# A change to a kernel

A Trainium2 kernel in Tile for eight cores. Each change is traced through the code before it is run; then its result is given, and at the end why.

## The inputs

From the reference program:

~~~python
kernel_name = 'mk_prb_d1_jaxref_r8_8ea115'
_drawn_inputs = setup_float32
def setup_float32(seed: int=0):
    np.random.seed(seed)
    _w = jnp.asarray
    def _L0_attn_setup():
        import jax, jax.numpy as jnp
        import numpy as np
        N_EMBD = 128
        N_HEAD = 16
        HEAD_DIM = N_EMBD // N_HEAD
        LATENT_DIM = N_EMBD // 2
        B, T = (4, 256)
        key = jax.random.key(0)
        ks = jax.random.split(key, 5)
        def init(k, fan_in, fan_out):
            bound = 1.0 / np.sqrt(fan_in)
            return jax.random.uniform(k, (fan_in, fan_out), jnp.float32, -bound, bound)
        return {'x': jax.random.normal(ks[0], (B, T, N_EMBD), jnp.float32), 'Wc_down': init(ks[1], N_EMBD, LATENT_DIM), 'Wq_up': init(ks[2], LATENT_DIM, N_EMBD), 'Wkv_up': init(ks[3], LATENT_DIM, 2 * HEAD_DIM), 'Wc_proj': init(ks[4], N_EMBD, N_EMBD)}
    _L0_attn_in = _L0_attn_setup()
    def _L0_ffn_setup():
        import jax, jax.numpy as jnp
        import numpy as np
        B, S, D, F, E, NS, K = (2, 128, 128, 512, 8, 8, 2)
        FS = F // NS
        key = jax.random.key(0)
        ks = jax.random.split(key, 8)
        scale = 0.02
        return {'hidden_states': jax.random.normal(ks[0], (B, S, D), jnp.float32), 'gate_W': jax.random.normal(ks[1], (E, D), jnp.float32) * scale, 'w1_e': jax.random.normal(ks[2], (E, D, F), jnp.float32) * scale, 'w3_e': jax.random.normal(ks[3], (E, D, F), jnp.float32) * scale, 'w2_e': jax.random.normal(ks[4], (E, F, D), jnp.float32) * scale, 'w1_s': jax.random.normal(ks[5], (NS, D, FS), jnp.float32) * scale, 'w3_s': jax.random.normal(ks[6], (NS, D, FS), jnp.float32) * scale, 'w2_s': jax.random.normal(ks[7], (NS, FS, D), jnp.float32) * scale}
    _L0_ffn_in = _L0_ffn_setup()
    _d = {'L0_attn_x': _L0_attn_in['x'], 'L0_attn_Wc_down': _L0_attn_in['Wc_down'], 'L0_attn_Wq_up': _L0_attn_in['Wq_up'], 'L0_attn_Wkv_up': _L0_attn_in['Wkv_up'], 'L0_attn_Wc_proj': _L0_attn_in['Wc_proj'], 'L0_ffn_gate_W': _L0_ffn_in['gate_W'], 'L0_ffn_w1_e': _L0_ffn_in['w1_e'], 'L0_ffn_w3_e': _L0_ffn_in['w3_e'], 'L0_ffn_w2_e': _L0_ffn_in['w2_e'], 'L0_ffn_w1_s': _L0_ffn_in['w1_s'], 'L0_ffn_w3_s': _L0_ffn_in['w3_s'], 'L0_ffn_w2_s': _L0_ffn_in['w2_s']}
    _x0 = _d['L0_attn_x']
    _d['L0_attn_x'] = jax.random.normal(jax.random.fold_in(jax.random.key(0), 1), (8, 512, 128), dtype=_x0.dtype)
    del _x0
    return _d
def setup_float32(seed=0):
    import zlib
    import numpy as np
    out = dict(_drawn_inputs(seed))
    spreads = {}
    factors = {'L0_attn_Wc_down': 2.803,
     'L0_attn_Wq_up': 8.0,
     'L0_attn_Wkv_up': 2.872,
     'L0_attn_Wc_proj': 2.883,
     'L0_ffn_gate_W': 8.0,
     'L0_ffn_w1_e': 8.0,
     'L0_ffn_w3_e': 8.0,
     'L0_ffn_w2_e': 8.0,
     'L0_ffn_w1_s': 8.0,
     'L0_ffn_w3_s': 8.0,
     'L0_ffn_w2_s': 8.0}
    for name, (base, spread) in spreads.items():
        noise = np.random.default_rng([zlib.crc32(name.encode()), seed]).standard_normal(out[name].shape)
        drawn = base * np.exp(spread * noise) if base else spread * noise
        out[name] = jnp.asarray(drawn.astype(out[name].dtype))
    for name, factor in factors.items():
        out[name] = (out[name] * factor).astype(out[name].dtype)
    return out
def setup_inputs():
    return {k: jnp.asarray(v).astype(jnp.bfloat16) for k, v in setup_float32(0).items()}
~~~

## The kernel

This version passes the check below.

~~~python
import numpy as np
import ml_dtypes
import concourse.bass as bass
import concourse.tile as tile
from concourse import mybir
F32 = mybir.dt.float32
BF = mybir.dt.bfloat16
ALU = mybir.AluOpType
ACTF = mybir.ActivationFunctionType
AX = mybir.AxisListType
CAP = 64
NS = 32
SHIFT = 55.0
SCALE = float(1.0 / np.sqrt(8.0))
def input_shard_spec():
    return {"L0_attn_x": (("core_a", "core_b", "hbm"), None, None)}
def _consts():
    p = np.arange(128)
    c = {}
    c["ident"] = np.eye(128)
    c["kmask"] = (p[:, None] // 8 == np.arange(16)[None, :]).astype(np.float64)
    s = np.arange(NS)
    c["cmask"] = np.where(s[None, :] > p[:, None], -1e30, 0.0)
    c["tri"] = (p[:, None] < p[None, :]).astype(np.float64)
    c["iota"] = np.tile(np.arange(1, CAP + 1), (128, 1))
    c["kone"] = np.tile(((p % 32 == 16) | (p % 32 == 17)).astype(np.float64)[None, :], (128, 1))
    names = list(c)
    offs, o = {}, 0
    for n in names:
        offs[n] = (o, c[n].shape[1])
        o += c[n].shape[1]
    b = np.concatenate([c[n] for n in names], axis=1).astype(ml_dtypes.bfloat16)
    f = np.zeros((128, 2), np.float32)
    f[:, 0] = np.where((p % 32 >= 8) & (p % 32 < 16), -1.0, 0.0)
    f[:, 1] = 1e-5
    return b, f, offs
def kernel(tc, ins, outs):
    nc = tc.nc
    x = ins["L0_attn_x"]
    wd, wq, wkv, wp = (ins["L0_attn_" + n] for n in ("Wc_down", "Wq_up", "Wkv_up", "Wc_proj"))
    gw = ins["L0_ffn_gate_W"]
    w1, w3, w2 = (ins["L0_ffn_" + n] for n in ("w1_e", "w3_e", "w2_e"))
    w1s, w3s, w2s = (ins["L0_ffn_" + n] for n in ("w1_s", "w3_s", "w2_s"))
    out = outs[0]
    cb, cf, offs = _consts()
    cb_d = nc.inline_tensor(cb, name="cb")
    cf_d = nc.inline_tensor(cf, name="cf")
    from contextlib import ExitStack
    es = ExitStack()
    with es:
        cp = es.enter_context(tc.sbuf_pool(name="cp", bufs=1))
        wk = es.enter_context(tc.sbuf_pool(name="wk", bufs=2))
        pp = es.enter_context(tc.sbuf_pool(name="pp", bufs=3))
        ps = es.enter_context(tc.psum_pool(name="ps", bufs=4))
        def m(shape=(128, 512), dt=F32):
            return ps.tile(list(shape), dt, tag="m", name="m")
        def big(shape):
            return ps.tile(list(shape), F32, tag="s2", name="s2", bufs=2)
        x_sb = cp.tile([128, 4, 128], BF, name="x_sb")
        nc.sync.dma_start(out=x_sb[:], in_=x[0].rearrange("(p i) d -> p i d", i=4))
        cbs = cp.tile([128, cb.shape[1]], BF, name="cbs")
        nc.sync.dma_start(out=cbs[:], in_=cb_d[:, :])
        wd_sb = cp.tile([128, 64], BF, name="wd_sb")
        nc.sync.dma_start(out=wd_sb[:], in_=wd[:, :])
        C = {n: cbs[:, o:o + w] for n, (o, w) in offs.items()}
        cfs = cp.tile([128, 2], F32, name="cfs")
        nc.sync.dma_start(out=cfs[:], in_=cf_d[:, :])
        wqkv = cp.tile([64, 144], BF, name="wqkv")
        nc.scalar.dma_start(out=wqkv[:, 0:128], in_=wq[:, :])
        nc.scalar.dma_start(out=wqkv[:, 128:144], in_=wkv[:, :])
        gw_sb = cp.tile([8, 128], BF, name="gw_sb")
        w1s_sb = cp.tile([128, 8, 64], BF, name="w1s_sb")
        w3s_sb = cp.tile([128, 8, 64], BF, name="w3s_sb")
        nc.sync.dma_start(out=w1s_sb[:], in_=w1s.rearrange("n d f -> d n f"))
        nc.sync.dma_start(out=w3s_sb[:], in_=w3s.rearrange("n d f -> d n f"))
        nc.sync.dma_start(out=gw_sb[:], in_=gw[:, :])
        w2s_sb = cp.tile([128, 4, 128], BF, name="w2s_sb")
        nc.sync.dma_start(out=w2s_sb[:], in_=w2s.rearrange("n f d -> (n f) d").rearrange("(p o) d -> p o d", o=4))
        wp_sb = cp.tile([128, 128], BF, name="wp_sb")
        nc.sync.dma_start(out=wp_sb[:], in_=wp[:, :])
        w1_sb = cp.tile([128, 8, 512], BF, name="w1_sb")
        w3_sb = cp.tile([128, 8, 512], BF, name="w3_sb")
        w2_sb = cp.tile([128, 8, 4, 128], BF, name="w2_sb")
        for q in range(4):
            e0, e1 = 2 * q, 2 * q + 2
            nc.sync.dma_start(out=w1_sb[:, e0:e1, :], in_=w1[e0:e1].rearrange("e d f -> d e f"))
            nc.sync.dma_start(out=w3_sb[:, e0:e1, :], in_=w3[e0:e1].rearrange("e d f -> d e f"))
        for q in range(4):
            e0, e1 = 2 * q, 2 * q + 2
            nc.sync.dma_start(out=w2_sb[:, e0:e1, :, :], in_=w2[e0:e1].rearrange("e (p o) d -> p e o d", o=4))
        eps = cp.tile([128, 1], F32, name="eps")
        nc.gpsimd.memset(eps[:], 1e-5)
        scr = cp.tile([128, 2], F32, name="scr")
        nc.vector.memset(scr[:], 1.0)
        nc.scalar.activation(out=scr[:, 0:1], in_=scr[:, 1:2], func=ACTF.Sqrt)
        dummy = cp.tile([128, 512], BF, name="dummy")
        nc.vector.memset(dummy[:], 0.0)
        ones = cp.tile([128, 128], BF, name="ones")
        nc.gpsimd.memset(ones[:], 1.0)
        one = cp.tile([1, 512], BF, name="one")
        nc.vector.memset(one[:], 1.0)
        warm = m()
        for _ in range(9):
            nc.tensor.matmul(warm[:], lhsT=dummy[:, 0:128], rhs=dummy[:], start=True, stop=True)
        negm = cp.tile([128, 4, 16, 32], BF, name="negm")
        nc.gpsimd.memset(negm[:], 0.0)
        nc.gpsimd.memset(negm[:, :, :, 17], -198.0)
        wqst = cp.tile([128, 2, 4, 4, 32], BF, name="wqst")
        nc.vector.memset(wqst[:], 0.0)
        wkst = cp.tile([128, 2, 4, 32], BF, name="wkst")
        nc.vector.memset(wkst[:], 0.0)
        kpad = cp.tile([128, 4, 512], BF, name="kpad")
        nc.gpsimd.memset(kpad[:], 0.0)
        va = cp.tile([128, 4, 9], BF, name="va")
        nc.gpsimd.memset(va[:], 1.0)
        st = cp.tile([128, 4, 6], F32, name="st")
        mv = cp.tile([128, 4, 2], F32, name="mv")
        for i in range(4):
            nc.vector.bn_stats(out=st[:, i, :], in_=x_sb[:, i, :])
        for i in range(4):
            nc.vector.bn_aggr(out=mv[:, i, :], in_=st[:, i, :])
        rstd = cp.tile([128, 4], F32, name="rstd")
        std = cp.tile([128, 4], F32, name="std")
        nc.scalar.activation(out=std[:], in_=mv[:, :, 1], func=ACTF.Sqrt, bias=eps[:], scale=1.0)
        nc.vector.reciprocal(rstd[:], std[:])
        def warmup(n, w=512):
            for _ in range(n):
                nc.tensor.matmul(warm[:, 0:w], lhsT=dummy[:, 0:128], rhs=dummy[:, 0:w], start=True, stop=True)
        wdT_ps = m((64, 128), BF)
        nc.tensor.transpose(wdT_ps[:], wd_sb[:], C["ident"])
        wdT = cp.tile([64, 128], BF, name="wdT")
        nc.scalar.copy(wdT[:], wdT_ps[:])
        warmup(4, 256)
        xnb = cp.tile([128, 4, 128], BF, name="xnb")
        xh = cp.tile([128, 512], BF, name="xh")
        xhp = xh[:].rearrange("c (p i) -> c i p", i=4)
        xts = []
        for ii in range(2):
            xt_ps = m((128, 2, 128), BF)
            xts.append(xt_ps)
            for i in (2 * ii, 2 * ii + 1):
                nc.vector.tensor_scalar(xnb[:, i, :], x_sb[:, i, :], mv[:, i, 0:1], rstd[:, i:i + 1], op0=ALU.subtract, op1=ALU.mult)
                nc.tensor.transpose(xt_ps[:, i % 2, :], xnb[:, i, :], C["ident"])
        warmup(2, 256)
        wf_ps = m((128, 144))
        nc.tensor.matmul(wf_ps[:], lhsT=wdT[:], rhs=wqkv[:], start=True, stop=True)
        wf = cp.tile([128, 2, 144], BF, name="wf")
        nc.scalar.copy(wf[:, 0, :], wf_ps[:])
        wkrep = cp.tile([128, 16, 8], BF, name="wkrep")
        nc.scalar.copy(wkrep[:], wf[:, 0, None, 128:136].to_broadcast([128, 16, 8]))
        for ii in range(2):
            nc.scalar.copy(xhp[:, 2 * ii:2 * ii + 2, :], xts[ii][:])
        q_ps = m()
        nc.tensor.matmul(q_ps[:], lhsT=wf[:, 0, 0:128], rhs=xh[:], start=True, stop=True)
        kr_ps = m((128, NS))
        nc.tensor.matmul(kr_ps[:], lhsT=wkrep[:].rearrange("l h d -> l (h d)"), rhs=xh[:, 0:NS], start=True, stop=True)
        qt = cp.tile([128, 512], BF, name="qt")
        nc.scalar.copy(qt[:], q_ps[:])
        kbd = cp.tile([128, 16, NS], BF, name="kbd")
        nc.vector.tensor_tensor(kbd[:], C["kmask"][:, :, None].to_broadcast([128, 16, NS]),
                                kr_ps[:, None, :].to_broadcast([128, 16, NS]), op=ALU.mult)
        qa = cp.tile([128, 4, 512], BF, name="qa")
        kk = cp.tile([128, 512], BF, name="kk")
        nc.vector.tensor_tensor(wf[:, 1, :], wf_ps[:], wf[:, 0, :], op=ALU.subtract)
        for z in range(2):
            for r in range(2):
                nc.vector.tensor_copy(wkst[:, z, :, 8 * r:8 * r + 8], wf[:, z, None, 128:136].to_broadcast([128, 4, 8]))
                nc.gpsimd.tensor_copy(wqst[:, z, :, :, 8 * r:8 * r + 8], wf[:, z, 0:128].rearrange("l (g j d) -> l g j d", g=4, j=4))
        warmup(3)
        def sample(g):
            sm = m((128, 4, 4, NS))
            for i in range(4):
                nc.tensor.matmul(sm[:, i, :, :], lhsT=qt[:, i * 128:(i + 1) * 128], rhs=kbd[:, 4 * g:4 * g + 4, :], start=True, stop=(i > 0))
                if i == 0:
                    nc.tensor.matmul(sm[:, 0, :, :], lhsT=C["ident"], rhs=C["cmask"][:, None, :].to_broadcast([128, 4, NS]), start=False, stop=True)
            nc.vector.tensor_reduce(out=negm[:, :, 4 * g:4 * g + 4, 16], in_=sm[:], axis=AX.X, op=ALU.max, negate=True)
        def stack(g):
            qg = m()
            for z in range(2):
                nc.tensor.matmul(qg[:], lhsT=wqst[:, z, g, :, :].rearrange("l j c -> l (j c)"), rhs=xh[:], start=(z == 0), stop=False)
            for i in range(4):
                nc.tensor.matmul(qg[:, i * 128:(i + 1) * 128], lhsT=negm[:, i, 4 * g:4 * g + 4, :].rearrange("p j c -> p (j c)"),
                                 rhs=C["ident"], start=False, stop=(i == 3))
            (nc.scalar.copy if g == 0 else nc.vector.tensor_copy)(qa[:, g, :], qg[:])
        sample(0)
        k_ps = big((128, 2, 512))[:, 0, :]
        for z in range(2):
            nc.tensor.matmul(k_ps, lhsT=wkst[:, z, :, :].rearrange("l j c -> l (j c)"), rhs=xh[:], start=(z == 0), stop=False)
        nc.tensor.matmul(k_ps, lhsT=C["kone"][0:1, :], rhs=one[:], start=False, stop=True)
        kh = cp.tile([128, 512], BF, name="kh")
        nc.scalar.copy(kh[:], k_ps)
        nc.scalar.activation(out=scr[:, 0:1], in_=kh[:, 0:1], func=ACTF.Exp)
        warmup(2)
        stack(0)
        nc.vector.scalar_tensor_tensor(kk[:], kh[:], cfs[:, 0:1], k_ps, op0=ALU.mult, op1=ALU.add)
        for j in range(4):
            r = slice(32 * j, 32 * j + 32)
            nc.vector.tensor_copy(kpad[r, j, :], kk[r, :])
        hs = cp.tile([128, 4, 512], BF, name="hs")
        w1f = w1s_sb[:].rearrange("d n f -> d (n f)").rearrange("d (p o) -> d p o", o=4)
        w3f = w3s_sb[:].rearrange("d n f -> d (n f)").rearrange("d (p o) -> d p o", o=4)
        def shared():
            for o in range(4):
                gp, up_ = m(), m()
                nc.tensor.matmul(gp[:], lhsT=w1f[:, :, o], rhs=xh[:], start=True, stop=True)
                nc.tensor.matmul(up_[:], lhsT=w3f[:, :, o], rhs=xh[:], start=True, stop=True)
                th = wk.tile([128, 512], BF, tag="sg", name="sg", bufs=3)
                nc.scalar.activation(out=th[:], in_=gp[:], func=ACTF.Tanh, scale=0.5)
                t = wk.tile([128, 512], BF, tag="st", name="st")
                nc.vector.scalar_tensor_tensor(t[:], th[:], 1.0, gp[:], op0=ALU.add, op1=ALU.mult)
                nc.vector.scalar_tensor_tensor(hs[:, o, :], t[:], 0.03125, up_[:], op0=ALU.mult, op1=ALU.mult)
                yield
        yt = cp.tile([128, 4, 128], BF, name="yt")
        rla = cp.tile([128, 4, 4, 4], F32, name="rla")
        probs = {}
        def scores(g):
            pa, pb = [], []
            probs[g] = (pa, pb, [])
            def score(dst, j, b, t0):
                n = dst.shape[-1]
                nc.tensor.matmul(dst, lhsT=kpad[:, j, b * 128:(b + 1) * 128], rhs=qa[:, g, t0:t0 + n], start=True, stop=True)
            for jp in range(2):
                for kind in range(2):
                    s2 = big((128, 2, 512))
                    for jj in range(2):
                        j = 2 * jp + jj
                        if kind == 0:
                            score(s2[:, jj, :], j, 0, 0)
                        else:
                            score(s2[:, jj, 0:384], j, 1, 128)
                            score(s2[:, jj, 384:512], j, 3, 384)
                    p = pp.tile([128, 2, 512], BF, tag="pa%d" % kind, name="p", bufs=6)
                    nc.scalar.activation(out=p[:], in_=s2[:], func=ACTF.Exp, scale=SCALE)
                    for a in ((0,) if kind == 0 else (0, 384)):
                        nc.gpsimd.affine_select(out=p[:, :, a:a + 128], in_=p[:, :, a:a + 128], compare_op=ALU.is_ge, fill=0.0, base=0,
                                                pattern=[[0, 2], [1, 128]], channel_multiplier=-1)
                    (pa if kind == 0 else pb).append(p)
                    yield
            s2 = big((128, 4, 256))
            for j in range(4):
                score(s2[:, j, :], j, 2, 256)
            pc = pp.tile([128, 4, 256], BF, tag="pc", name="pc", bufs=3)
            nc.scalar.activation(out=pc[:], in_=s2[:], func=ACTF.Exp, scale=SCALE)
            nc.gpsimd.affine_select(out=pc[:, :, 0:128], in_=pc[:, :, 0:128], compare_op=ALU.is_ge, fill=0.0, base=0,
                                    pattern=[[0, 4], [1, 128]], channel_multiplier=-1)
            probs[g][2].append(pc)
            yield
        def attend(g):
            pa, pb, pcs = probs.pop(g)
            y = m((128, 4, 4, 9))
            for j in range(4):
                A, B = pa[j // 2][:, j % 2, :], pb[j // 2][:, j % 2, :]
                for i in range(4):
                    for b in range(i + 1):
                        if b == 0:
                            w = A[:, i * 128:(i + 1) * 128]
                        elif b == 1:
                            w = B[:, (i - 1) * 128:i * 128]
                        elif b == 2:
                            w = pcs[0][:, j, (i - 2) * 128:(i - 1) * 128]
                        else:
                            w = B[:, 384:512]
                        nc.tensor.matmul(y[:, i, j, :], lhsT=w, rhs=va[:, b, :], start=(b == 0), stop=(b == i))
                yield
            rl = rla[:, g, :, :]
            nc.vector.reciprocal(rl, y[:, :, :, 8])
            flg = fl[:, 16 * g:16 * g + 16].rearrange("p (i j) -> p i j", i=4)
            nc.vector.tensor_scalar(flg, rl, 1e34, None, op0=ALU.is_gt)
            nc.vector.scalar_tensor_tensor(flg, rl, 1e-36, flg, op0=ALU.is_lt, op1=ALU.add)
            yield
            nc.vector.tensor_tensor(yt[:, :, 32 * g:32 * g + 32].rearrange("p i (j d) -> p i j d", j=4), y[:, :, :, 0:8],
                                    rla[:, g, :, :, None].to_broadcast([128, 4, 4, 8]), op=ALU.mult)
        h = cp.tile([128, 8, 2, 4, 128], BF, name="h")
        obs = cp.tile([128, 4, 4, 128], BF, name="obs")
        w1v = w1_sb[:].rearrange("d e (p o) -> d e p o", o=4)
        w3v = w3_sb[:].rearrange("d e (p o) -> d e p o", o=4)
        fl = cp.tile([128, 96], BF, name="fl")
        fli = cp.tile([1, 1], mybir.dt.int32, name="fli")
        def unit(e, hf, silu, tag="m"):
            rhs = xg[:, e, 2 * hf:2 * hf + 2, :].rearrange("p i c -> p (i c)")
            if tag == "s":
                gu = big((128, 2, 4, 128))
                gu = (gu[:, 0, :, :], gu[:, 1, :, :])
            else:
                gu = (m((128, 4, 128))[:], m((128, 4, 128))[:])
            for k, w in enumerate((w1v, w3v)):
                for o in range(4):
                    nc.tensor.matmul(gu[k][:, o, :], lhsT=w[:, e, :, o], rhs=rhs, start=True, stop=True)
            sg = wk.tile([128, 4, 128], BF, tag="sg", name="sg", bufs=3)
            hd = h[:, e, hf, :, :]
            nc.scalar.activation(out=sg[:], in_=gu[0], func=ACTF.Silu if silu else ACTF.Tanh, scale=1.0 if silu else 0.5)
            yield
            if silu:
                nc.vector.scalar_tensor_tensor(hd, sg[:], 2.0, gu[1], op0=ALU.mult, op1=ALU.mult)
            else:
                t = wk.tile([128, 4, 128], BF, tag="st", name="st")
                nc.vector.scalar_tensor_tensor(t[:], sg[:], 1.0, gu[0], op0=ALU.add, op1=ALU.mult)
                yield
                nc.vector.tensor_tensor(hd, t[:], gu[1], op=ALU.mult)
        def up(es, hf, silu, tags="m"):
            for n, e in enumerate(es):
                for _ in unit(e, hf, silu, tags[n % len(tags)]):
                    pass
                yield
        def down(hf, qq):
            o_ps = m((128, 2, 2, 128))
            for q in range(2):
                for i in range(2):
                    for o in range(4):
                        for z in range(2):
                            e = 4 * qq + 2 * q + z
                            nc.tensor.matmul(o_ps[64 * z:64 * z + 64, q, i, :], lhsT=h[:, e, hf, o, 64 * i:64 * i + 64], rhs=w2_sb[:, e, o, :], start=(o == 0), stop=(o == 3))
            q0, i0 = 2 * qq, 2 * hf
            nc.vector.tensor_tensor(obs[:, q0:q0 + 2, i0:i0 + 2, :], o_ps[:], gsl[:, q0:q0 + 2, i0:i0 + 2, None].to_broadcast([128, 2, 2, 128]), op=ALU.mult)
        def mix(*its):
            its = list(its)
            while its:
                its = [it for it in its if next(it, "end") != "end"]
        from itertools import chain
        gates = cp.tile([128, 4, 8], BF, name="gates")
        disp = cp.tile([128, 4, 8, CAP], BF, name="disp")
        xg = cp.tile([128, 8, 4, CAP], BF, name="xg")
        cmb = cp.tile([128, 4, 4, 128], BF, name="cmb")
        pos = cp.tile([128, 4, 8], BF, name="pos")
        def route():
            xrT_ps = m((128, 512), BF)
            for i in range(4):
                nc.tensor.transpose(xrT_ps[:, i * 128:(i + 1) * 128], x_sb[:, i, :], C["ident"])
            xrT = cp.tile([128, 512], BF, name="xrT")
            nc.vector.tensor_copy(xrT[:], xrT_ps[:])
            gt_ps = m((128, 8), BF)
            nc.tensor.transpose(gt_ps[:], gw_sb[:], C["ident"][0:8, 0:8])
            gwt = cp.tile([128, 8], BF, name="gwt")
            nc.vector.tensor_copy(gwt[:], gt_ps[:])
            lg_ps = m((128, 5, 8))
            for i in range(4):
                nc.tensor.matmul(lg_ps[:, i, :], lhsT=xrT[:, i * 128:(i + 1) * 128], rhs=gwt[:], start=True, stop=True)
            nc.tensor.matmul(lg_ps[:, 4, :], lhsT=ones[:], rhs=gwt[:], start=True, stop=True)
            gs = cp.tile([128, 4, 8], F32, name="gs")
            nc.vector.tensor_tensor(gs[:], mv[:, :, 0:1].to_broadcast([128, 4, 8]), lg_ps[:, None, 4, :].to_broadcast([128, 4, 8]), op=ALU.mult)
            lg = cp.tile([128, 4, 8], F32, name="lg")
            nc.vector.tensor_tensor(lg[:], lg_ps[:, 0:4, :], gs[:], op=ALU.subtract)
            nc.vector.tensor_tensor(lg[:], lg[:], rstd[:, :, None].to_broadcast([128, 4, 8]), op=ALU.mult)
            top = cp.tile([128, 4, 8], F32, name="top")
            for i in range(4):
                nc.vector.max(out=top[:, i, :], in_=lg[:, i, :])
            sel = cp.tile([128, 4, 8], BF, name="sel")
            nc.vector.tensor_tensor(sel[:], lg[:], top[:, :, 1:2].to_broadcast([128, 4, 8]), op=ALU.is_ge)
            pos_ps = m((128, 4, 8))
            nc.tensor.matmul(pos_ps[:].rearrange("p i e -> p (i e)"), lhsT=C["tri"], rhs=sel[:].rearrange("p i e -> p (i e)"), start=True, stop=True)
            nc.vector.scalar_tensor_tensor(pos[:], pos_ps[:], 1.0, sel[:], op0=ALU.add, op1=ALU.mult)
            ex = cp.tile([128, 4, 8], F32, name="ex")
            nc.vector.tensor_tensor(ex[:], lg[:], top[:, :, 0:1].to_broadcast([128, 4, 8]), op=ALU.subtract)
            nc.scalar.activation(out=ex[:], in_=ex[:], func=ACTF.Exp)
            sume = cp.tile([128, 4], F32, name="sume")
            nc.vector.tensor_reduce(out=sume[:], in_=ex[:], axis=AX.X, op=ALU.add)
            nc.vector.reciprocal(sume[:], sume[:])
            nc.vector.scalar_tensor_tensor(ex[:], ex[:], 0.25, sel[:], op0=ALU.mult, op1=ALU.mult)
            nc.vector.tensor_tensor(gates[:], ex[:], sume[:, :, None].to_broadcast([128, 4, 8]), op=ALU.mult)
        def values():
            v_ps = m((128, 4, 8))
            for i in range(4):
                for z in range(2):
                    nc.tensor.matmul(v_ps[:, i, :], lhsT=xh[:, i * 128:(i + 1) * 128], rhs=wf[:, z, 136:144], start=(z == 0), stop=(z == 1))
            nc.vector.tensor_copy(va[:, :, 0:8], v_ps[:])
        def gather(i):
            nc.vector.tensor_tensor(disp[:, i, :, :], C["iota"][:, None, :].to_broadcast([128, 8, CAP]),
                                    pos[:, i, :, None].to_broadcast([128, 8, CAP]), op=ALU.is_equal)
            xg_ps = m()
            nc.tensor.matmul(xg_ps[:], lhsT=xnb[:, i, :], rhs=disp[:, i, :, :].rearrange("p e c -> p (e c)"), start=True, stop=True)
            nc.vector.tensor_copy(xg[:, :, i, :], xg_ps[:].rearrange("p (e c) -> p e c", e=8))
        gsl = cp.tile([128, 4, 4], F32, name="gsl")
        def slots():
            gs_ps = m((128, 4, 4, 2))
            for i in range(4):
                ct = m((128, 4, 128), BF)
                for q in range(4):
                    d = disp[:, i, 2 * q:2 * q + 2, :].rearrange("p e c -> p (e c)")
                    nc.tensor.transpose(ct[:, q, :], d, C["ident"])
                    nc.tensor.matmul(gs_ps[:, q, i, :], lhsT=d, rhs=gates[:, i, 2 * q:2 * q + 2], start=True, stop=True)
                nc.vector.tensor_copy(cmb[:, i, :, :], ct[:])
                yield
            for z in range(2):
                nc.vector.tensor_copy(gsl[64 * z:64 * z + 64, :, :], gs_ps[64 * z:64 * z + 64, :, :, z])
        s0, s1 = scores(0), scores(1)
        next(s0)
        next(s0)
        route()
        next(s0)
        next(s0)
        sample(1)
        stack(1)
        next(s0)
        next(s1)
        sample(2)
        stack(2)
        next(s1)
        values()
        next(s1)
        sample(3)
        stack(3)
        next(s1)
        gather(0)
        next(s1)
        gather(1)
        nc.vector.tensor_scalar(fl[:, 64:96], pos[:].rearrange("p i e -> p (i e)"), CAP + 0.5, None, op0=ALU.is_gt)
        def gathers():
            for i in (2, 3):
                gather(i)
                yield
        mix(scores(2), chain(gathers(), shared()), chain(attend(0), attend(1)))
        mix(scores(3), chain(slots(), up(range(0, 2), 0, False)), attend(2))
        es.enter_context(tc.manual_schedule(engines={mybir.EngineType.PE, mybir.EngineType.Activation, mybir.EngineType.DVE}))
        def end(it):
            for _ in it:
                pass
        ua = unit(2, 0, False, "m")
        next(ua)
        at = attend(3)
        for _ in range(4):
            next(at)
        next(ua)
        ub = unit(3, 0, False, "s")
        next(ub)
        next(at)
        end(ua)
        warmup(4)
        f_ps = big((1, 2, 512))[:, 0, 0:96]
        nc.tensor.matmul(f_ps, lhsT=ones[:, 0:1], rhs=fl[:], start=True, stop=True)
        nc.vector.tensor_reduce(out=fli[:], in_=f_ps, axis=AX.X, op=ALU.max)
        end(at)
        end(ub)
        end(unit(4, 0, False, "m"))
        bad = nc.values_load(fli[0:1, 0:1], min_val=0, max_val=256)
        with tc.If(bad > 0, preferred_fallthrough_block=False):
            cm = cp.tile([128, 896], BF, name="cm")
            nc.gpsimd.memset(cm[:], 0.0)
            nc.gpsimd.affine_select(out=cm[:], in_=cm[:], compare_op=ALU.is_ge, fill=-1e30, base=384, pattern=[[-1, 896]], channel_multiplier=1)
            kt_ps = m((8, 512))
            for z in range(2):
                nc.tensor.matmul(kt_ps[:], lhsT=wf[:, z, 128:136], rhs=xh[:], start=(z == 0), stop=(z == 1))
            kt = cp.tile([8, 2, 512], BF, name="kt")
            nc.vector.tensor_copy(kt[:, 0, :], kt_ps[:])
            nc.vector.tensor_tensor(kt[:, 1, :], kt_ps[:], kt[:, 0, :], op=ALU.subtract)
            with tc.For_i(0, 16, 1) as hh:
                with tc.For_i(0, 4, 1) as ii:
                    qh_ps = m((8, 128))
                    for z in range(2):
                        nc.tensor.matmul(qh_ps[:], lhsT=wf[:, z, bass.ds(hh * 8, 8)], rhs=xh[:, bass.ds(ii * 128, 128)], start=(z == 0), stop=(z == 1))
                    qh = wk.tile([8, 2, 128], BF, tag="qh", name="qh")
                    nc.vector.tensor_copy(qh[:, 0, :], qh_ps[:])
                    nc.vector.tensor_tensor(qh[:, 1, :], qh_ps[:], qh[:, 0, :], op=ALU.subtract)
                    sc = m()
                    for n, (zq, zk) in enumerate(((0, 0), (0, 1), (1, 0))):
                        nc.tensor.matmul(sc[:], lhsT=qh[:, zq, :], rhs=kt[:, zk, :], start=(n == 0), stop=False)
                    nc.tensor.matmul(sc[:], lhsT=C["ident"], rhs=cm[:, bass.ds(384 - ii * 128, 512)], start=False, stop=True)
                    mx = wk.tile([128, 2], F32, tag="mx", name="mx")
                    nc.vector.tensor_reduce(out=mx[:, 0:1], in_=sc[:], axis=AX.X, op=ALU.max)
                    nc.vector.tensor_scalar(mx[:, 1:2], mx[:, 0:1], -SCALE, None, op0=ALU.mult)
                    pr_ = wk.tile([128, 512], BF, tag="pr", name="pr")
                    nc.scalar.activation(out=pr_[:], in_=sc[:], func=ACTF.Exp, scale=SCALE, bias=mx[:, 1:2])
                    pt_ps = m((128, 512), BF)
                    for b in range(4):
                        nc.tensor.transpose(pt_ps[:, b * 128:(b + 1) * 128], pr_[:, b * 128:(b + 1) * 128], C["ident"])
                    pt = wk.tile([128, 512], BF, tag="pt", name="pt")
                    nc.vector.tensor_copy(pt[:], pt_ps[:])
                    ys = m((128, 9))
                    for b in range(4):
                        nc.tensor.matmul(ys[:], lhsT=pt[:, b * 128:(b + 1) * 128], rhs=va[:, b, :], start=(b == 0), stop=(b == 3))
                    nc.vector.reciprocal(mx[:, 0:1], ys[:, 8:9])
                    nc.vector.tensor_tensor(yt[:, bass.ds(ii, 1), bass.ds(hh * 8, 8)].rearrange("p x d -> p (x d)"), ys[:, 0:8], mx[:, 0:1].to_broadcast([128, 8]), op=ALU.mult)
            rt = cp.tile([128, 4, 128], F32, name="rt")
            nc.vector.memset(rt[:], 0.0)
            with tc.For_i(0, 8, 1) as ee:
                hx = wk.tile([128, 4, 512], BF, tag="hx", name="hx", bufs=1)
                with tc.For_i(0, 4, 1) as oo:
                    gx, ux = m(), m()
                    nc.tensor.matmul(gx[:], lhsT=w1v[:, bass.ds(ee, 1), :, bass.ds(oo, 1)].rearrange("d x p y -> d (x p y)"), rhs=xh[:], start=True, stop=True)
                    nc.tensor.matmul(ux[:], lhsT=w3v[:, bass.ds(ee, 1), :, bass.ds(oo, 1)].rearrange("d x p y -> d (x p y)"), rhs=xh[:], start=True, stop=True)
                    sx = wk.tile([128, 512], BF, tag="sg", name="sg", bufs=3)
                    nc.scalar.activation(out=sx[:], in_=gx[:], func=ACTF.Silu)
                    nc.vector.scalar_tensor_tensor(hx[:, bass.ds(oo, 1), :].rearrange("f x t -> f (x t)"), sx[:], 2.0, ux[:], op0=ALU.mult, op1=ALU.mult)
                hxv = hx[:].rearrange("f o (p i) -> f o p i", i=4)
                with tc.For_i(0, 4, 1) as ii:
                    ox = m((128, 1, 128))
                    for o in range(4):
                        nc.tensor.matmul(ox[:, 0, :], lhsT=hxv[:, o, :, bass.ds(ii, 1)].rearrange("f p x -> f (p x)"), rhs=w2_sb[:, bass.ds(ee, 1), o, :].rearrange("f x d -> f (x d)"), start=(o == 0), stop=(o == 3))
                    tx = wk.tile([128, 1, 128], F32, tag="tx", name="tx", bufs=1)
                    nc.vector.tensor_tensor(tx[:], ox[:], gates[:, bass.ds(ii, 1), bass.ds(ee, 1)].to_broadcast([128, 1, 128]), op=ALU.mult)
                    nc.vector.tensor_tensor(rt[:, bass.ds(ii, 1), :], rt[:, bass.ds(ii, 1), :], tx[:], op=ALU.add)
            nc.vector.tensor_tensor(x_sb[:], x_sb[:], rt[:], op=ALU.add)
            nc.vector.memset(cmb[:], 0.0)
        yT = cp.tile([128, 512], BF, name="yT")
        def turn():
            yT_ps = m((128, 512), BF)
            for i in range(4):
                nc.tensor.transpose(yT_ps[:, i * 128:(i + 1) * 128], yt[:, i, :], C["ident"])
            nc.vector.tensor_copy(yT[:], yT_ps[:])
        yTv = yT[:].rearrange("c (p i) -> c p i", i=4)
        hsv = hs[:].rearrange("f o (p i) -> f o p i", i=4)
        mine = [cp.tile([128, 2, 128], BF, name="mine%d" % z) for z in range(2)]
        every = [cp.tile([128, 8, 256], BF, name="every%d" % z) for z in range(2)]
        outv = out.rearrange("r (p i) d -> p r i d", i=4)
        fins = {}
        def base(z):
            fin = fins[z] = m((128, 2, 128))
            for i in (2 * z, 2 * z + 1):
                f = fin[:, i % 2, :]
                nc.tensor.matmul(f, lhsT=C["ident"], rhs=x_sb[:, i, :], start=(i % 2 == 0), stop=False)
                for o in range(4):
                    nc.tensor.matmul(f, lhsT=hsv[:, o, :, i], rhs=w2s_sb[:, o, :], start=False, stop=False)
                nc.tensor.matmul(f, lhsT=yTv[:, :, i], rhs=wp_sb[:], start=False, stop=False)
        def combine(z, qs):
            for q in qs:
                for i in (2 * z, 2 * z + 1):
                    nc.tensor.matmul(fins[z][:, i % 2, :], lhsT=cmb[:, i, q, :], rhs=obs[:, q, i, :], start=False, stop=(i % 2 == 1 and q == 3))
        def send(z):
            nc.scalar.copy(mine[z][:], fins[z][:])
            cc.remote_dma_broadcast_einops(every[z][:], mine[z][:].rearrange("p i d -> p (i d)"), remote_sem=cc.sems[z], repeat="R p f -> S p R f")
        with tc.collective(replica_groups=[list(range(8))], shared_outs=[e[:] for e in every], sems=2) as cc:
            end(unit(5, 0, True, "s"))
            end(unit(6, 0, True, "s"))
            turn()
            down(0, 0)
            end(unit(7, 0, True, "m"))
            end(unit(0, 1, True, "s"))
            end(unit(1, 1, True, "s"))
            base(0)
            down(0, 1)
            end(unit(2, 1, True, "s"))
            end(unit(3, 1, True, "m"))
            combine(0, range(4))
            send(0)
            end(unit(4, 1, True, "s"))
            end(unit(5, 1, True, "s"))
            down(1, 0)
            end(unit(6, 1, True, "s"))
            end(unit(7, 1, True, "s"))
            base(1)
            combine(1, (0, 1))
            down(1, 1)
            combine(1, (2, 3))
            send(1)
            for z in range(2):
                cc.wait_inc(cc.sems[z], 16, acquire=[every[z][:]])
        for z in range(2):
            nc.sync.dma_start(out=outv[:, :, 2 * z:2 * z + 2, :], in_=every[z][:].rearrange("p r (i d) -> p r i d", i=2))
~~~

## The check

Each version is built for the chip and then run in the instruction-level simulator with its race detector on. The run must end, and the outputs must be finite and agree with the reference within bounds. A version can fail by a data race, a semaphore race, a deadlock, NaN or inf, wrong values, a read of memory that it has not written, or a refusal by the build. The simulator fills memory that was never written with NaN and refuses most reads of bytes that still belong to an earlier tile. Tile gives a tile its slot at its first write; tiles of one tag take their slots in the order in which the code first writes them, while other ready work may be reordered; a deadlock over slots is found when the kernel is built.

## Change 1, to the kernel above

~~~diff
--- before.py
+++ after.py
@@ -109,8 +109,6 @@
         nc.vector.memset(wqst[:], 0.0)
         wkst = cp.tile([128, 2, 4, 32], BF, name="wkst")
         nc.vector.memset(wkst[:], 0.0)
-        kpad = cp.tile([128, 4, 512], BF, name="kpad")
-        nc.gpsimd.memset(kpad[:], 0.0)
         va = cp.tile([128, 4, 9], BF, name="va")
         nc.gpsimd.memset(va[:], 1.0)
         st = cp.tile([128, 4, 6], F32, name="st")
@@ -193,9 +191,6 @@
         warmup(2)
         stack(0)
         nc.vector.scalar_tensor_tensor(kk[:], kh[:], cfs[:, 0:1], k_ps, op0=ALU.mult, op1=ALU.add)
-        for j in range(4):
-            r = slice(32 * j, 32 * j + 32)
-            nc.vector.tensor_copy(kpad[r, j, :], kk[r, :])
         hs = cp.tile([128, 4, 512], BF, name="hs")
         w1f = w1s_sb[:].rearrange("d n f -> d (n f)").rearrange("d (p o) -> d p o", o=4)
         w3f = w3s_sb[:].rearrange("d n f -> d (n f)").rearrange("d (p o) -> d p o", o=4)
@@ -218,7 +213,7 @@
             probs[g] = (pa, pb, [])
             def score(dst, j, b, t0):
                 n = dst.shape[-1]
-                nc.tensor.matmul(dst, lhsT=kpad[:, j, b * 128:(b + 1) * 128], rhs=qa[:, g, t0:t0 + n], start=True, stop=True)
+                nc.tensor.matmul(dst, lhsT=kk[32 * j:32 * j + 32, b * 128:(b + 1) * 128], rhs=qa[32 * j:32 * j + 32, g, t0:t0 + n], start=True, stop=True)
             for jp in range(2):
                 for kind in range(2):
                     s2 = big((128, 2, 512))
~~~

### Trace

1. The diff, in order.
 - Hunk 1 drops the SBUF tile `kpad` ([128, 4, 512] BF) and its GpSimd memset.
 - Hunk 2 drops the four VectorE copies from `kk[r, :]` into `kpad[r, j, :]`.
 - Hunk 3 changes both operands in `score`: `lhsT` becomes `kk[32j:32j+32, 128b:128b+128]` and `rhs` becomes `qa[32j:32j+32, g, t0:t0+n]`. The contraction falls from 128 to 32 rows. Destinations in the tag `s2` stay as they were.

2. Does any reader of `kpad` remain? Its users were the memset, the copies and `score`, and all three are edited. The fallback under `tc.If` uses `kt`, not `kpad`. No semaphore is written by hand for `kpad`, so no wait is orphaned. SBUF use shrinks by 4096 bytes per partition. This closes.

3. Who writes the new operand? `nc.vector.scalar_tensor_tensor(kk[:], kh[:], cfs[:, 0:1], k_ps, ...)` fills all 128 rows and 512 columns before `scores(0)` is traced. `qa[:, g, :]` is filled on all rows by `stack(g)`: `stack(0)` precedes the first `next(s0)`, `stack(1)` precedes the first `next(s1)`, and `stack(2)` and `stack(3)` precede the mixes that read them. No unwritten read.

4. Is the arithmetic the same? Old `kpad[:, j, :]` held `kk` on rows 32j..32j+31 and zero on the others. Rows outside the band added zero, so the 32-row product gives the same sum. For j=0, rows 0..31; j=2, rows 64..95; j=3, rows 96..127. Values agree if the writes land.

5. Are the operands legal? `lhsT` is [32, 128] and `rhs` is [32, n], both starting at partition 32j, that is 0, 32, 64 or 96. The Trainium skill's TensorE page allows row tile positions at those four starts, taken from where the operands start. The output starts at partition 0 and covers 128 partitions. Legal.

6. What has changed in execution? Previously each score used all 128 rows. Now j=0..3 sit in four different row groups, and the TensorE page has matmuls of different row tiles running concurrently, with starts about 4 ns apart. Completion in program order does not prevent overlapping writes. The PSUM page says different row tiles cannot access one bank at the same time, and that software must synchronize them. So which banks do the destinations fall in?

7. First trip, `jp=0, kind=0`: `big((128, 2, 512))` is 4096 bytes per partition, two 2 KiB banks. j=0 writes `s2[:, 0, :]`, all of the first bank; j=1 writes `s2[:, 1, :]`, all of the second. One row tile per bank: clean.

8. Middle trip, `jp=1, kind=1`: j=2 writes columns 0:384 and 384:512 of the first bank, j=3 the same of the second. Two writes share a bank but come from one row tile, and they are in disjoint columns. Clean.

9. Last trip: `s2 = big((128, 4, 256))`. Each `s2[:, j, :]` is 256 × 4 = 1024 bytes. j=0 takes bytes 0..1023 and j=1 bytes 1024..2047, both in the first bank. j=2 and j=3 take 2048..3071 and 3072..4095, both in the second bank. Each output covers all four quadrants.

10. Does anything separate j=0 from j=1 here? The loop is `for j in range(4): score(s2[:, j, :], j, 2, 256)`: consecutive TensorE instructions, row tile 0 then row tile 32, same bank × quadrants. They share one tile and one engine, so only queue order stands between them. No wait is written. With N=256 they stream for far longer than the 4 ns offset. The PSUM page records the hardware collision error for exactly two TensorE writes from different row tiles to one bank × quadrant. The suspicion is followed to a failure.

11. Could other ready matmuls be scheduled between them? Possibly, but the pattern occurs for two banks in each of four groups, and no wait or drain is written between the two matmuls of a pair. `start=True` on each does no harm to values, since nothing accumulates there.

12. Slot reuse: `s2` keeps two slots of two banks, and `m` four of one, eight banks as before. Tile orders the Exp read before reuse. No deadlock arises from the diff.

13. Weighing: operands, values and space close. The remaining fault is the `pc` score block, where row tiles 0/32 and 64/96 write a shared bank unordered. Forecast: the race check reports a PSUM bank conflict between two score matmuls, first in group 0.

Verdict before the run: it fails with a data race (chance of passing: 10 in 100).

### Result

The version failed with a data race.

~~~text
concourse.bass_interp.WorkerRaceCondition: Worker process crashed during simulation: 1 (exit code 1), 2 (exit code 1), 3 (exit code 1), 4 (exit code 1), 5 (exit code 1), 6 (exit code 1), 7 (exit code 1), 8 (exit code 1)
Worker 1 raised bass_rust.PsumBankConflict: PSUM bank conflict (core 0): PE WRITE(s2_361) and the earlier PE WRITE(s2_361) both use PSUM bank 6, partitions 0-31, and nothing orders them: the earlier instruction is PE instruction #158 and engine PE is only synchronized with PE instructions through #132. PSUM collision: two Tensor Engine matmuls from different row tiles (stationary operands at SBUF partitions 0 and 32, tiling mode 32x128) write the same PSUM bank quadrant (partitions 0-127 and 0-127) without ordering. The PE array runs different row tiles of one tiling mode concurrently; on trn2 [cut]
Prior Instruction I-362 :  PE Matmult wait:S[Activation_88]>=15 out=[dt.float32@s2_361_set:[[1024, 128], [1, 256]]] in=[dt.bfloat16@qa_224_set+256:[[2048, 32], [1, 256]], dt.bfloat16@kk_225_set+256:[[512, 32], [1, 128]]] start_tensor_calc=True stop_tensor_calc=True tile_size=(32, 128) tile_position=(0, 0) ldweights=False  layer=timed_kernel
Current Instruction I-363 :  PE Matmult out=[dt.float32@s2_361_set+256:[[1024, 128], [1, 256]]] in=[dt.bfloat16@qa_224_set+65792:[[2048, 32], [1, 256]], dt.bfloat16@kk_225_set+16640:[[512, 32], [1, 128]]] start_tensor_calc=True stop_tensor_calc=True tile_size=(32, 128) tile_position=(32, 0) ldweights=False  layer=timed_kernel
Prior Instruction Traceback:
File "kernel.py", line 388, in kernel
next(s0)
File "kernel.py", line 236, in scores
score(s2[:, j, :], j, 2, 256)
File "kernel.py", line 216, in score
nc.tensor.matmul(dst, lhsT=kk[32 * j:32 * j + 32, b * 128:(b + 1) * 128], rhs=qa[32 * j:32 * j + 32, g, t0:t0 + n], start
~~~

## Trying a fix

Step 9 found this fault: matmuls I-362 and I-363, stationary operands at partitions 0 and 32, write one bank of s2_361, bank 6, unordered. The message is cut after "on trn2". This repair gives each row tile its own bank, for j=2 and j=3 too.

~~~diff
--- before.py
+++ after.py
@@ -232,9 +232,10 @@
                     (pa if kind == 0 else pb).append(p)
                     yield
-            s2 = big((128, 4, 256))
-            for j in range(4):
-                score(s2[:, j, :], j, 2, 256)
             pc = pp.tile([128, 4, 256], BF, tag="pc", name="pc", bufs=3)
-            nc.scalar.activation(out=pc[:], in_=s2[:], func=ACTF.Exp, scale=SCALE)
+            for jp in range(2):
+                s2 = big((128, 2, 512))
+                for jj in range(2):
+                    score(s2[:, jj, 0:256], 2 * jp + jj, 2, 256)
+                nc.scalar.activation(out=pc[:, 2 * jp:2 * jp + 2, :], in_=s2[:, :, 0:256], func=ACTF.Exp, scale=SCALE)
             nc.gpsimd.affine_select(out=pc[:, :, 0:128], in_=pc[:, :, 0:128], compare_op=ALU.is_ge, fill=0.0, base=0,
                                     pattern=[[0, 4], [1, 128]], channel_multiplier=-1)
~~~

Each bank now takes one row tile per s2 tile, and a later tile in that slot waits for the Exp that read the former one. The two Exps fill all of pc before its mask, and the yields stay at five per group. PSUM stays at eight banks. The new risk is one more s2 tile per group; each is read at once, so a slot deadlock is unlikely. A hidden conflict elsewhere remains possible. Chance of passing: 90 in 100.

The patched version passed the check.

The pass confirms that, with one row tile per bank in the third block, the check finds no conflict, wrong value or slot deadlock; the patched version was not run on a chip. This cures the fault and keeps the 32-row operands. It gives up the single Exp over `pc` and half of each bank in that block, and it needs one more turn of `s2` per group, six instead of five. No other printed line needs mending.

## Why change 1 failed

The deciding rule is on the Trainium skill's PSUM page: different row tiles may not access one PSUM bank at the same time, and software has to order them. Queue order on TensorE does not do that.

Before the change `kpad` kept the same 1024-byte outputs safe, because its 128-row operands used the whole array height.

A chip is exposed too: the page records measured error 1004 at 4 or more fp32 columns per matmul, and here there are 256.

The trace in hindsight. Steps 6, 9 and 10 decided it. Step 4's zero-row argument and step 5's legal start partitions hold against the code, and the patched version's pass agrees with both. Step 11's doubt is settled for the reported pair: whether or not other work ran between the two matmuls, which the message does not print, nothing ordered them. Step 13 placed the fault first in group 0, and the traceback's `next(s0)` agrees. The pair `j` = 2 and 3 was not reported, since the run stopped at the first; by the same arithmetic it shares a bank, and the patched version separates it too. Step 12's space count, two slots of two banks and four of one, still holds after the patch, and so does its finding of no deadlock.

To carry over. When a full-height matmul operand is replaced by slices that fall in different row tiles, count the bytes and partitions of every output and check that no two matmuls from different row tiles of one tiling mode, consecutive or not, write one PSUM bank and quadrant unordered. A bank for each row tile is the simple way.
